# A change to a kernel

A Trainium2 kernel in raw Bass. Each change is traced through the code before it is run; then its result is given, and at the end why.

## The inputs

The reference program's inputs, by name, type and shape:

~~~text
L0_attn_x: float32 [2, 4096, 512]
L0_attn_time_maa_x: float32 [512]
L0_attn_time_maa: float32 [4, 1, 1, 512]
L0_attn_maa_w1: float32 [128, 512]
L0_attn_maa_w2: float32 [4, 32, 512]
L0_attn_decay_w1: float32 [64, 512]
L0_attn_decay_w2: float32 [64, 512]
L0_attn_aaa_w1: float32 [16, 512]
L0_attn_aaa_w2: float32 [16, 512]
L0_attn_kkk_w1: float32 [16, 512]
L0_attn_kkk_w2: float32 [16, 512]
L0_attn_gate_w1: float32 [128, 512]
L0_attn_gate_w2: float32 [128, 512]
L0_attn_ma_w1: float32 [16, 512]
L0_attn_ma_w2: float32 [16, 512]
L0_attn_mk_w1: float32 [16, 512]
L0_attn_mk_w2: float32 [16, 512]
L0_attn_time_decay: float32 [512]
L0_attn_time_faaaa: float32 [512]
L0_attn_time_aaaaa: float32 [512]
L0_attn_time_misc_a: float32 [512]
L0_attn_time_misc_k: float32 [512]
L0_attn_Wr: float32 [512, 512]
L0_attn_Wk: float32 [512, 512]
L0_attn_Wv: float32 [512, 512]
L0_attn_Wo: float32 [512, 512]
L0_attn_ln_w: float32 [512]
L0_attn_ln_b: float32 [512]
L0_ffn_weight_q: int8 [512, 512]
L0_ffn_weight_scale: float32 [512]
L0_ffn_bias: float32 [512]
~~~

## The kernel

This version passes the check below. Parts that the changes do not touch are left out, as marked.

~~~python
from contextlib import ExitStack
import concourse.bass as bass
from concourse import mybir
F32 = mybir.dt.float32
BF16 = mybir.dt.bfloat16
I32 = mybir.dt.int32
ALU = mybir.AluOpType
ACT = mybir.ActivationFunctionType
AX = mybir.AxisListType
P = 128
HS = 32
CHUNK = 32
# ... lines 13 to 24 left out
def count(i, per_tile, k):
    return i * per_tile + k
def rwkv_ffn_kernel(nc, a, out):
    B, T, C = a["x"].shape
    KB = C // P
    QH = P // HS
    NC = TB // CHUNK
    G = KB * B * NC
    GS = KB * B
    TOK = B * TB
    W = KB * TOK
    NT = T // TB
    assert TOK == P and W == 512 and C % P == 0
    with ExitStack() as ctx:
# ... lines 39 to 42 left out
        w_r, w_k, w_v, w_o = (sb(f"w_{n}", [P, KB, C]) for n in "rkvo")
        w_ffn_int = sb("w_ffn_int", [P, KB, C, 2], I32)
        w_ffn = sb("w_ffn", [P, KB, C], BF16)
        w_maa1 = sb("w_maa1", [P, KB, P])
        w_maa2 = sb("w_maa2", [P, 4, C])
        w_hwa = sb("w_hwa", [P, KB, P])
        w_hk = sb("w_hk", [P, KB, P])
        w_gate1 = sb("w_gate1", [P, KB, P])
        w2 = sb("w2", [P, 5, C])
        DEC, AAA, MA, KKK, MK = range(5)
        w_gate2 = sb("w_gate2", [P, C])
        maa_x, faaaa, ln_w, ln_b = (sb(n, [P, KB]) for n in ("maa_x", "faaaa", "ln_w", "ln_b"))
        maa = sb("maa", [P, 4, KB])
# ... lines 56 to 62 left out
        head_f = sb("head_f", [P, KB, P])
# ... lines 64 to 75 left out
        xT = sb("xT", [P, KB, B, TB + 1])
        xx = sb("xx", [P, KB, B, TB])
        mix = sb("mix", [P, KB, B, TB])
        lo = sb("lo", [P, TOK])
        XWA, XK, XV, XRG = range(4)
        xm = [sb(f"xm_{n}", [P, KB, B, TB]) for n in ("wa", "k", "v", "rg")]
        hid = [sb(f"hid_{n}", [P, TOK]) for n in ("wa", "k", "g")]
# ... lines 83 to 96 left out
        def in_spare(groups):
            lo_, hi_ = spare_used[0], spare_used[0] + groups * HS
            assert hi_ <= KB * C * 2
# ... lines 100 to 127 left out
        qT = sb("qT", [P, KB, TOK], BF16)
        x2b = sb("x2b", [P, C])
        o_sb = sb("o_sb", [P, C])
        banks = [ctx.enter_context(nc.psum_tensor(f"bank{n}", [P, 512], F32)) for n in range(8)]
        fb, ob, rb = banks[:3], banks[3], banks[4:]
        MIX_BANK = (2, 0, 2, 2)
# ... lines 134 to 137 left out
        (p_xT, p_lo, p_xm, p_hid, p_hg, p_z, p_a, p_ma, p_mk, p_k, p_kkk, p_ss, p_v, p_r) = (
            sem(f"p_{n}") for n in "xT lo xm hid hg z a ma mk k kkk ss v r".split())
        (v_st1, v_xn, v_xx, v_mix, v_xm, v_sigc, v_w, v_cum, v_kk, v_ss, v_kkn, v_a, v_b, v_k1,
# ... lines 141 to 143 left out
        (a_carry, a_xT, a_lo, a_hid, a_hg, a_z, a_sig, a_a, a_ma, a_mk, a_k, a_sq, a_lnsig, a_p, a_pinv,
         a_lnss, a_rn, a_ew, a_v, a_r) = (
            sem(f"a_{n}") for n in
            "carry xT lo hid hg z sig a ma mk k sq lnsig p pinv lnss rn ew v r".split())
        g_rs1, g_xm, g_k2, g_k3, g_k4, g_b0 = (sem(f"g_{n}") for n in "rs1 xm k2 k3 k4 b0".split())
        (p_sb, p_sk, p_p1, p_p2, p_p3, p_t3, p_et, p_t, p_rhs, p_u, p_s, p_g, p_rk) = (
# ... lines 150 to 155 left out
        g_bl, g_kl, g_qk, g_pt, g_et, g_t0, g_sold = (sem(f"g_{n}") for n in "bl kl qk pt et t0 sold".split())
# ... lines 157 to 167 left out
        ] + [
            (w_ffn_int[:].rearrange("p k n two -> p k (n two)"),
             a["weight_q"].bitcast(I32).rearrange("(k p) n -> p k n", p=P)),
            (w_gate2[:], a["gate_w2"]),
# ... lines 172 to 181 left out
        padded_loads = [
# ... lines 183 to 187 left out
            (w2[0:R1, DEC, :], a["decay_w2"]),
            (w2[LIN:LIN + R2, AAA, :], a["aaa_w2"]),
            (w2[LIN + R2:LIN + 2 * R2, MA, :], a["ma_w2"]),
            (w2[0:R2, KKK, :], a["kkk_w2"]),
            (w2[LIN:LIN + R2, MK, :], a["mk_w2"]),
            (w2[ONE_ROW:ONE_ROW + 1, DEC, :], a["time_decay"]),
            (w2[ONE_ROW:ONE_ROW + 1, AAA, :], a["time_aaaaa"]),
            (w2[ONE_ROW:ONE_ROW + 1, MA, :], a["time_misc_a"]),
            (w2[ONE_ROW:ONE_ROW + 1, MK, :], a["time_misc_k"]),
        ] + [(w_maa2[RG * g:RG * (g + 1), g, :], a["maa_w2"][g]) for g in range(4)]
# ... lines 198 to 208 left out
        def pairs(bank):
            return bank[:].rearrange("p (g j t) -> p g j t", j=2, t=CHUNK)
        def singles(bank, n=0):
            return bank[:, n * GH * HS:(n + 1) * GH * HS].rearrange("p (g t) -> p g t", t=HS)
# ... lines 213 to 215 left out
        def step_part(bank, part):
            return bank[:, 0:U_AT].rearrange("p (g j t) -> p g j t", j=3, t=CHUNK)[:, :, part, :]
        def solutions(bank):
            return bank[:, U_AT:].rearrange("p (g t) -> p g t", t=HS)
# ... lines 220 to 259 left out
        def _(pool):
# ... lines 261 to 265 left out
            pool.memset(w_maa2[:], 0.0).then_inc(zeroed, 1)
            pool.memset(w_hwa[:], 0.0).then_inc(zeroed, 1)
            pool.memset(w_hk[:], 0.0).then_inc(zeroed, 1)
            pool.memset(w2[:], 0.0).then_inc(zeroed, 1)
# ... lines 270 to 305 left out
            def mixed_inputs(i, first, last):
                for n in range(first, last + 1):
                    pool.wait_ge(v_xm, count(i, 4, n + 1))
                    add(xm[n][:], xm[n][:], xT[:, :, :, 1:]).then_inc(g_xm, 1)
            def key_gate(i):
# ... lines 311 to 313 left out
                pool.wait_ge(a_k, count(i, 1, 1))
# ... lines 315 to 337 left out
            def bonus(m):
                pool.wait_ge(v_q, count(m, 1, 1))
                mul(qk, aq[:, :, 1, :], kt[:]).then_inc(g_qk, 1)
# ... lines 341 to 356 left out
            def tile_step(i, mix=True, project=True, solve=True, finish=True):
# ... lines 358 to 363 left out
                if solve:
# ... lines 365 to 369 left out
                    bonus(m)
                if project:
                    key_gate(i)
                if finish:
# ... lines 374 to 376 left out
                if mix:
                    mixed_inputs(j, XWA, XK)
# ... lines 379 to 381 left out
                if finish:
                    norm2_rstd(n)
                if mix:
                    mixed_inputs(j, XV, XRG)
                if finish:
# ... lines 387 to 389 left out
            tile_step(-1, project=False, solve=False, finish=False)
            tile_step(0, solve=False, finish=False)
            tile_step(1, finish=False)
# ... lines 393 to 398 left out
        def _(act):
            def run(out_, in_, func, **kw):
                return nc.scalar.activation(out_, in_, func, **kw)
            def front_transposed(i):
# ... lines 403 to 407 left out
                run(xT[:, :, :, 1:], fb[0][:].rearrange("p (k b t) -> p k b t", k=KB, b=B),
                    ACT.Copy).then_inc(a_xT, 1)
            def low_rank(i):
                act.wait_ge(p_lo, count(i, 1, 1))
                run(lo[:], fb[1][:, 0:TOK], ACT.Tanh).then_inc(a_lo, 1)
            def hidden(i, n):
                act.wait_ge(p_hid, count(i, 2, n + 1))
                bank = fb[n]
                run(hid[n][0:LIN, :], bank[0:LIN, 0:TOK], ACT.Tanh)
                run(hid[n][LIN:, :], bank[LIN:, 0:TOK], ACT.Identity, bias=one_row[LIN:, :]).then_inc(a_hid, 1)
            def gate_hidden(i):
                act.wait_ge(p_hg, count(i, 1, 1))
                run(hid[2][:], fb[1][:, 0:TOK], ACT.Tanh).then_inc(a_hg, 1)
            def keys(i):
                act.wait_ge(p_k, count(i, 1, 1))
                act.wait_ge(g_k4, count(i, 1, 0))
                run(kraw[:], fb[0][:], ACT.Copy).then_inc(a_k, 1)
            def decay_gate(i):
                act.wait_ge(p_z, count(i, 1, 1))
                run(z[:], fb[2][:], ACT.Copy).then_inc(a_z, 1)
                run(sig[:], fb[2][:], ACT.Sigmoid).then_inc(a_sig, 1)
            def squares(i):
                act.wait_ge(v_kk, count(i, 1, 1))
                run(sq[:], kk[:], ACT.Square).then_inc(a_sq, 1)
            def a_gate(i):
                act.wait_ge(p_a, count(i, 1, 1))
                act.wait_ge(v_b, count(i, 1, 0))
                run(ga[:], fb[0][:], ACT.Sigmoid).then_inc(a_a, 1)
            def ma_gate(i):
                act.wait_ge(p_ma, count(i, 1, 1))
                run(gma[:], fb[1][:], ACT.Sigmoid).then_inc(a_ma, 1)
            def mk_gate(i):
                act.wait_ge(p_mk, count(i, 1, 1))
                run(gmk[:], fb[0][:], ACT.Sigmoid).then_inc(a_mk, 1)
# ... lines 442 to 457 left out
            def queries(i):
                act.wait_ge(p_r, count(i, 1, 1))
                act.wait_ge(v_q, count(i, 1, 0))
                run(r_raw, fb[1][:].rearrange("p (g t) -> p g t", t=CHUNK), ACT.Copy).then_inc(a_r, 1)
            def values(i):
                act.wait_ge(p_v, count(i, 1, 1))
                act.wait_ge(v_kept, count(i, 1, 0))
                run(val[:], fb[2][:], ACT.Copy).then_inc(a_v, 1)
# ... lines 466 to 468 left out
            def power1(m, h):
                act.wait_ge(p_p1, count(m, 2, h + 1))
                run(pw[:, half(h), 0, :], singles(rb[h]), ACT.Copy).then_inc(a_p1, 1)
# ... lines 472 to 475 left out
                act.wait_ge(p_u, count(m, STEPS, step(c, h)))
                run(u_sb[:, step_half(h)], solutions(step_bank(c, h)), ACT.Copy).then_inc(a_u, 1)
            def outputs(m, c, h):
                act.wait_ge(v_snew, count(m, STEPS, step(c, h)))
                act.wait_ge(p_yc, count(m, 1, 0))
                run(y_sb[:].rearrange("p (g c t) -> p g c t", c=NC, t=CHUNK)[:, step_half(h), c, :],
                    step_part(step_bank(c, h), OUT), ACT.Copy).then_inc(a_y, 1)
            def output_gate(m):
                act.wait_ge(p_g, count(m, 1, 1))
                act.wait_ge(v_yg, count(m, 1, 0))
                run(gate[:], fb[0][:], ACT.Copy).then_inc(a_g, 1)
            def centred(n):
                act.wait_ge(p_yc, count(n, 1, 1))
                run(ysq[:], ob[:], ACT.Square).then_inc(a_ysq, 1)
                run(yc[:], ob[:], ACT.Copy).then_inc(a_yc, 1)
            def log_variance(n):
                act.wait_ge(p_var, count(n, 1, 1))
                run(gn_rstd[:], ob[:], ACT.Ln, bias=gn_eps[:]).then_inc(a_lnv, 1)
            def inverse_deviation(n):
                act.wait_ge(a_lnv, count(n, 1, 1))
                run(gn_rstd[:], gn_rstd[:], ACT.Exp, scale=-0.5).then_inc(a_rstd, 1)
            def quantised(n):
                act.wait_ge(p_qT, count(n, 1, 1))
                run(qT[:], ob[:].bitcast(BF16)[:, 0:W].rearrange("p (k t) -> p k t", k=KB),
                    ACT.Copy).then_inc(a_qT, 1)
            def tile_step(i, mix=True, project=True, solve=True, finish=True):
                j, m, n = i + 1, i - 1, i - 2
                if finish:
                    centred(n)
                if project:
                    keys(i)
                if solve:
                    power1(m, 0)
                if project:
                    squares(i)
                if solve:
                    power1(m, 1)
                if project:
                    decay_gate(i)
                    a_gate(i)
                if solve:
                    power(m, 0, p_p2, a_p2)
                if project:
                    ma_gate(i)
                if solve:
                    power(m, 1, p_p2, a_p2)
                if project:
                    mk_gate(i)
                if solve:
                    power(m, 0, p_p3, a_p3)
                if finish:
                    log_variance(n)
                if project:
                    logarithms(i)
                if solve:
                    power(m, 1, p_p3, a_p3)
                if finish:
                    inverse_deviation(n)
                if project:
                    queries(i)
                    exponentials(i)
                    key_decay(i)
                if solve:
                    cross(m, 0)
                    cross(m, 1)
                if project:
                    values(i)
                if mix:
                    front_transposed(j)
                    low_rank(j)
                if solve:
                    for h in range(2):
                        solution(m, 0, h)
                    output_gate(m)
                    for h in range(2):
                        outputs(m, 0, h)
                if project:
                    gate_hidden(i)
                if solve:
                    for h in range(2):
# ... lines 556 to 558 left out
                if mix:
                    for h in range(2):
                        hidden(j, h)
                if finish:
# ... lines 563 to 565 left out
            tile_step(-1, project=False, solve=False, finish=False)
            tile_step(0, solve=False, finish=False)
            tile_step(1, finish=False)
# ... lines 569 to 574 left out
        def _(dve):
# ... lines 576 to 588 left out
            def normalised(i):
                dve.wait_ge(g_rs1, count(i, 1, 1))
                dve.wait_ge(p_xT, count(i, 1, 0))
                V.tensor_scalar(xn[:], xin[:], mv1[:, 0:1], rs1[:, 1:2], ALU.subtract,
                                ALU.mult).then_inc(v_xn, 1)
            def shift_mix(i):
# ... lines 595 to 597 left out
                for k in range(KB):
# ... lines 599 to 601 left out
            def mixed_inputs(i, first, last):
                for n in range(first, last + 1):
                    dve.wait_ge(p_xm, count(i, 4, n + 1))
                    g = (1, 2, 3, 0)[n]
                    bank = fb[MIX_BANK[n]]
                    for k in range(KB):
                        ins = V.scalar_tensor_tensor(
                            xm[n][:, k], bank[:, k * TOK:(k + 1) * TOK].rearrange("p (b t) -> p b t", b=B),
                            maa[:, g, k:k + 1], xx[:, k], ALU.add, ALU.mult)
                    ins.then_inc(v_xm, 1)
            def removal_keys(i):
                dve.wait_ge(p_kkk, count(i, 1, 1))
                dve.wait_ge(a_k, count(i, 1, 1))
                tt(kk[:], fb[1][:], kraw[:], ALU.add).then_inc(v_kk, 1)
            def decay_sums(i):
                dve.wait_ge(a_sig, count(i, 1, 1))
                V.tensor_scalar(lnsig[:], sig[:], SIG_FLOOR, None, ALU.max).then_inc(v_sigc, 1)
                V.tensor_tensor_scan(cum[:], chunk_reset[:], sig[:], 0.0, ALU.mult, ALU.add).then_inc(v_cum, 1)
            def key_norm(i):
                dve.wait_ge(p_ss, count(i, 1, 1))
                V.tensor_scalar(rn[:], fb[2][:], KK_FLOOR, None, ALU.max).then_inc(v_ss, 1)
# ... lines 623 to 632 left out
            def removal_directions(i):
                dve.wait_ge(a_rn, count(i, 1, 1))
                dve.wait_ge(v_kk, count(i, 1, 1))
# ... lines 636 to 651 left out
            def token_major_values(m):
                dve.wait_ge(a_v, count(m, 1, 1))
# ... lines 654 to 660 left out
            def masked(out_, bank, mask):
                return tt(out_.rearrange("p g j t -> p g (j t)"),
                          bank[:].rearrange("p (g j) -> p g j", j=2 * CHUNK),
# ... lines 664 to 695 left out
            def bonus(m):
                dve.wait_ge(p_rk, count(m, 1, 1))
                dve.wait_ge(g_z3, count(m, 1, 0))
                tt(by_chunk(rkv), by_chunk(fb[1]), val_kept, ALU.mult).then_inc(v_rkv, 1)
            def head_norm(n):
# ... lines 701 to 703 left out
                for k in range(KB):
# ... lines 705 to 722 left out
                V.tensor_scalar(rs2[:, 0:1], mv2[:, 1:2], LN_EPS, None, ALU.add).then_inc(v_st2, 1)
            def quantise(n):
                dve.wait_ge(g_rs2, count(n, 1, 1))
                V.tensor_scalar(x2n[:], xres[:], mv2[:, 0:1], rs2[:, 1:2], ALU.subtract, ALU.mult).then_inc(v_x2n, 1)
                dve.wait_ge(v_x2n, count(n, 1, 1))
                V.tensor_reduce(qs[:, 0:1], x2n[:], AX.X, ALU.max, apply_absolute_value=True).then_inc(v_qs, 1)
                dve.wait_ge(v_qs, count(n, 3, 1))
                V.tensor_scalar(qs[:, 1:2], qs[:, 0:1], Q_EPS, 1.0 / 127.0, ALU.max, ALU.mult).then_inc(v_qs, 1)
                dve.wait_ge(v_qs, count(n, 3, 2))
                V.reciprocal(qs[:, 2:3], qs[:, 1:2]).then_inc(v_qs, 1)
                dve.wait_ge(v_qs, count(n, 3, 3))
                V.tensor_scalar(x2n[:], x2n[:], qs[:, 2:3], ROUND, ALU.mult, ALU.add).then_inc(v_q1, 1)
                dve.wait_ge(v_q1, count(n, 1, 1))
                V.tensor_scalar(q_bf[:], x2n[:], ROUND, 127.0, ALU.subtract, ALU.min).then_inc(v_q2, 1)
            def feed_forward(n):
                dve.wait_ge(p_ffn, count(n, 1, 1))
                V.scalar_tensor_tensor(o_sb[:], ob[:], qs[:, 1:2], ffn_scale[:], ALU.mult,
                                       ALU.mult).then_inc(v_ffn, 1)
            def tile_step(i, mix=True, project=True, solve=True, finish=True):
                j, m, n = i + 1, i - 1, i - 2
                if solve:
                    enter(m)
                    scores_b(m, 0)
                    token_major_values(m)
                    scores_b(m, 1)
                if mix:
                    norm_input(j)
                if solve:
                    scores_k(m, 0)
                if project:
                    removal_keys(i)
                if solve:
                    scores_k(m, 1)
                    transpose_power(m, 0, a_p1, v_p1T)
                if mix:
                    normalised(j)
                if solve:
                    transpose_power(m, 1, a_p1, v_p1T)
                if project:
                    decay_sums(i)
                    key_gate(i)
                if solve:
                    token_major_keys(m)
                    transpose_power(m, 0, a_p2, v_p2T)
                    add_power(m, 0, v_t1)
                if project:
                    key_norm(i)
                if solve:
                    transpose_power(m, 1, a_p2, v_p2T)
                    add_power(m, 1, v_t1)
                    transpose_power(m, 0, a_p3, v_p3T)
                    add_power(m, 0, v_t2)
                if project:
                    key_decay(i)
                if solve:
                    transpose_power(m, 1, a_p3, v_p3T)
                    add_power(m, 1, v_t2)
                    half_inverse(m, 0)
                if finish:
                    head_norm(n)
                if solve:
                    half_inverse(m, 1)
                if project:
                    removal_directions(i)
                if mix:
                    shift_mix(j)
                if solve:
                    inverse(m, 0)
                if finish:
                    gate_heads(n)
                if mix:
                    mixed_inputs(j, XWA, XWA)
                if solve:
                    inverse(m, 1)
                    right_hand_sides(m, 0, 0)
                    bonus(m)
                    right_hand_sides(m, 0, 1)
                if mix:
                    mixed_inputs(j, XK, XK)
                if solve:
                    update_state(m, 0, 0)
                if mix:
                    mixed_inputs(j, XV, XV)
                if finish:
# ... lines 807 to 811 left out
                if mix:
                    mixed_inputs(j, XRG, XRG)
                if finish:
# ... lines 815 to 817 left out
                if solve:
                    for h in range(2):
                        update_state(m, 1, h)
                if finish:
                    feed_forward(n)
            dve.wait_ge(loaded, ALL_LOADED)
            dve.wait_ge(const_done, 1)
            V.tensor_copy(w_ffn[:], w_ffn_int[:, :, :, 0])
            for k in range(KB):
                V.tensor_scalar(head_f[:, k, :], head_ones[:], faaaa[:, k:k + 1], None, ALU.mult)
            V.tensor_scalar(head_avg[:], head_ones[:], 1.0 / HS, None, ALU.mult).then_inc(dve_const, 1)
            dve.wait_ge(dve_const, 1)
            tt(head_center[:], ident[:], head_avg[:], ALU.subtract).then_inc(const_done, 1)
            tile_step(-1, project=False, solve=False, finish=False)
            tile_step(0, solve=False, finish=False)
            tile_step(1, finish=False)
            with dve.Fori(2, NT - 1) as i:
                tile_step(i)
            tile_step(NT - 1, mix=False)
            tile_step(NT, mix=False, project=False)
            tile_step(NT + 1, mix=False, project=False, solve=False)
        @block.tensor
        def _(pe):
            mm = nc.tensor.matmul
            def full(bank, weights, x, blocks, n=TOK):
                for o in blocks:
                    for k in range(KB):
# ... lines 845 to 852 stand in the diff
            def systems(groups):
                return [(n, g, quad(h)) for n, g in groups for h in range(QH)]
            def half_systems(h):
                return systems([(n, GH * h + n) for n in range(GH)])
            def part_systems(h, part):
                return half_systems(h)[part * GH * QH // 2:(part + 1) * GH * QH // 2]
            def step_systems(c, h):
                return systems([(j, (SH * h + j) * NC + c) for j in range(SH)])
            def hold():
                pe.sem_inc(pe_turns, 1)
            def transposed_input(i):
                pe.wait_ge(v_xn, count(i, 1, 1))
                pe.wait_ge(a_mk, count(i, 1, 0))
                for k in range(KB):
                    ins = nc.tensor.transpose(fb[0][:, k * TOK:(k + 1) * TOK], xn[:, k * P:(k + 1) * P], ident[:])
                ins.then_inc(p_xT, 1)
            def low_rank(i):
# ... lines 870 to 884 stand in the diff
                if n == 1:
                    pe.wait_ge(a_hg, count(i, 1, 0))
                full(fb[n], w, x, [0]).then_inc(p_hid, 1)
            def keys(i, blocks):
                if blocks[0] == 0:
                    pe.wait_ge(a_hid, count(i, 2, 1))
                    pe.wait_ge(g_xm, count(i, 4, XK + 1))
# ... lines 892 to 916 stand in the diff
                    pe.wait_ge(a_ma, count(i, 1, 1))
                ins = full(fb[1], w_r, xm[XRG], blocks)
                if blocks[-1] == KB - 1:
                    ins.then_inc(p_r, 1)
            def gate_hidden(i):
                pe.wait_ge(v_rkv, count(i, 1, 0))
                full(fb[1], w_gate1, xm[XRG], [0]).then_inc(p_hg, 1)
            def values(i, blocks):
                if blocks[0] == 0:
                    pe.wait_ge(g_xm, count(i, 4, XV + 1))
                    pe.wait_ge(v_ss, count(i, 1, 1))
# ... lines 928 to 943 stand in the diff
                             aq[q, g].rearrange("p j t -> p (j t)"), start=True, stop=True)
                return ins
            def scores_b(m, h, part):
                if h == 0 and part == 0:
                    pe.wait_ge(v_q, count(m, 1, 1))
                    pe.wait_ge(a_y, count(m, STEPS, 0))
                    hold()
                ins = scores(rb[h], h, part, bt)
                if part == 1:
                    ins.then_inc(p_sb, 1)
            def scores_k(m, h, part):
                if h == 0 and part == 0:
                    pe.wait_ge(v_k, count(m, 1, 1))
                    hold()
                ins = scores(rb[2 + h], h, part, kt)
                if part == 1:
                    ins.then_inc(p_sk, 1)
            def power1(m, h):
                pe.wait_ge(g_pt, count(m, 2, h + 1))
                pe.wait_ge(v_pm, count(m, 2, h + 1))
                hold()
                for n, g, q in half_systems(h):
                    ins = mm(rb[h][q, HS * n:HS * n + HS], pt[q, g, :], pm[q, g, 0, :], start=True, stop=True)
                ins.then_inc(p_p1, 1)
            def square_and_apply(m, h, part, transposed, inverse_so_far, done):
                if part == 0:
                    pe.wait_ge(transposed, count(m, 2, h + 1))
# ... lines 971 to 1001 left out
            def from_values(m, c, h):
                bank = step_bank(c, h)
# ... lines 1004 to 1009 left out
                for j, g, q in step_systems(c, h):
                    mm(bank[q, 3 * CHUNK * j:3 * CHUNK * (j + 1)], vT[q, g, :], km[q, g].rearrange("p j t -> p (j t)"),
                       start=(j == 0), stop=False, skip_group_check=True)
            def from_state(m, c, h):
                bank, old = step_bank(c, h), state[c % 2]
                pe.wait_ge(v_state, count(m, STEPS, step(c, h)))
                hold()
                for j, g, q in step_systems(c, h):
                    ins = mm(bank[q, 3 * CHUNK * j:3 * CHUNK * j + 2 * CHUNK], old[q, SH * h + j, :],
                             aq[q, g].rearrange("p j t -> p (j t)"), start=False, stop=False, skip_group_check=True)
                ins.then_inc(p_rhs, 1)
            def solve_step(m, c, h):
                bank = step_bank(c, h)
                pe.wait_ge(v_t, count(m, 2, h + 1))
                pe.wait_ge(v_rhs, count(m, STEPS, step(c, h)))
                hold()
                for j, g, q in step_systems(c, h):
                    ins = mm(bank[q, U_AT + HS * j:U_AT + HS * (j + 1)], pw[q, g, 1, :], rhs_sb[q, SH * h + j, :],
                             start=False, stop=True, skip_group_check=True)
                ins.then_inc(p_u, 1)
            def from_solutions(m, c, h):
                bank = step_bank(c, h)
                if c == 0 and h == 0:
                    pe.wait_ge(v_blT, count(m, 1, 1))
                pe.wait_ge(a_u, count(m, STEPS, step(c, h)))
                hold()
                for j, g, q in step_systems(c, h):
                    ins = mm(bank[q, 3 * CHUNK * j + CHUNK:3 * CHUNK * (j + 1)], u_sb[q, SH * h + j, :],
                             pm[q, g, 1:3].rearrange("p j t -> p (j t)"), start=False, stop=True,
                             skip_group_check=True)
                ins.then_inc(p_s, 1)
            def centre_heads(n):
                pe.wait_ge(a_y, count(n, STEPS, STEPS))
                pe.wait_ge(v_ffn, count(n, 1, 0))
                mm(ob[:], head_center[:], y_sb[:], start=True, stop=True).then_inc(p_yc, 1)
            def head_variance(n):
                pe.wait_ge(a_yc, count(n, 1, 1))
                mm(ob[:], head_avg[:], ysq[:], start=True, stop=True).then_inc(p_var, 1)
            def project_out(n, blocks):
                if blocks[0] == 0:
                    pe.wait_ge(v_yg, count(n, 1, 1))
                for k in blocks:
                    ins = mm(ob[:], yc[:, k * TOK:(k + 1) * TOK], w_o[:, k, :], start=(k == 0), stop=(k == KB - 1))
                if blocks[-1] == KB - 1:
                    ins.then_inc(p_o, 1)
            def quantised(n):
                pe.wait_ge(v_q2, count(n, 1, 1))
                for k in range(KB):
                    ins = nc.tensor.transpose(ob[:].bitcast(BF16)[:, k * TOK:(k + 1) * TOK],
                                              q_bf[:, k * P:(k + 1) * P], ident_bf[:])
                ins.then_inc(p_qT, 1)
            def feed_forward(n):
                pe.wait_ge(a_qT, count(n, 1, 1))
                for k in range(KB):
                    ins = mm(ob[:], qT[:, k, :], w_ffn[:, k, :], start=(k == 0), stop=(k == KB - 1))
# ... lines 1065 to 1216 stand in the diff
            tile_step(-1, project=False, solve=False, finish=False)
            tile_step(0, solve=False, finish=False)
            tile_step(1, finish=False)
            with pe.Fori(2, NT - 1) as i:
                tile_step(i)
            tile_step(NT - 1, mix=False)
            tile_step(NT, mix=False, project=False)
            tile_step(NT + 1, mix=False, project=False, solve=False)
def kernel(**inputs):
    import numpy as np
    import concourse.bacc as bacc
    from concourse.bass_utils import run_bass_kernel_spmd
    def turned(v):
        return np.ascontiguousarray(np.asarray(v).T)
    def by_channel(v):
        v = np.asarray(v)
        v = v.reshape(*v.shape[:-1], v.shape[-1] // P, P)
        return np.ascontiguousarray(np.moveaxis(v, -1, 0))
    given = {n.removeprefix("L0_attn_").removeprefix("L0_ffn_"): np.asarray(v) for n, v in inputs.items()}
    laid = {}
    for n, v in given.items():
        if n in ("maa_w1", "decay_w1", "aaa_w1", "kkk_w1", "gate_w1", "ma_w1", "mk_w1", "Wr", "Wk", "Wv", "Wo",
                 "weight_q"):
            v = turned(v)
        elif n == "time_maa":
            v = by_channel(v.reshape(4, -1))
        elif n in ("time_maa_x", "time_faaaa", "ln_w", "ln_b"):
            v = by_channel(v)
# ... lines 1245 to 1256 left out
~~~

## The check

Each version is built for the chip and then run in the instruction-level simulator with its race detector on. The run must end, and the outputs must be finite and agree with the reference within bounds. A version can fail by a data race, a semaphore race, a deadlock, NaN or inf, wrong values, a read of memory that it has not written, or a refusal by the build. The simulator fills memory that was never written with NaN and refuses most reads of bytes that still belong to an earlier tile.

## Change 1, to the kernel above

~~~diff
--- before.py
+++ after.py
@@ -845,8 +845,8 @@
                         ins = mm(bank[:, o * n:(o + 1) * n], weights[:, k, o * P:(o + 1) * P],
                                  x[:, k].rearrange("p b t -> p (b t)"), start=(k == 0), stop=(k == KB - 1))
                 return ins
-            def second(bank, weights, hidden):
-                for o in range(KB):
+            def second(bank, weights, hidden, blocks):
+                for o in blocks:
                     ins = mm(bank[:, o * TOK:(o + 1) * TOK], weights[:, o * P:(o + 1) * P], hidden[:],
                              start=True, stop=True)
                 return ins
@@ -870,15 +870,18 @@
                 pe.wait_ge(v_mix, count(i, 1, 1))
                 pe.wait_ge(a_r, count(i, 1, 0))
                 full(fb[1], w_maa1, mix, [0]).then_inc(p_lo, 1)
-            def mixed_input(i, n):
-                if n == XWA:
-                    pe.wait_ge(a_lo, count(i, 1, 1))
-                    pe.wait_ge(a_v, count(i, 1, 0))
-                if n == XV:
-                    pe.wait_ge(v_xm, count(i, 4, XWA + 1))
-                if n == XRG:
-                    pe.wait_ge(v_xm, count(i, 4, XV + 1))
-                second(fb[MIX_BANK[n]], w_maa2[:, (1, 2, 3, 0)[n], :], lo).then_inc(p_xm, 1)
+            def mixed_input(i, n, blocks):
+                if blocks[0] == 0:
+                    if n == XWA:
+                        pe.wait_ge(a_lo, count(i, 1, 1))
+                        pe.wait_ge(a_v, count(i, 1, 0))
+                    if n == XV:
+                        pe.wait_ge(v_xm, count(i, 4, XWA + 1))
+                    if n == XRG:
+                        pe.wait_ge(v_xm, count(i, 4, XV + 1))
+                ins = second(fb[MIX_BANK[n]], w_maa2[:, (1, 2, 3, 0)[n], :], lo, blocks)
+                if blocks[-1] == KB - 1:
+                    ins.then_inc(p_xm, 1)
             def hidden(i, n):
                 x, w = ((xm[XWA], w_hwa), (xm[XK], w_hk))[n]
                 pe.wait_ge(g_xm, count(i, 4, n + 1))
@@ -892,25 +895,40 @@
                 ins = full(fb[0], w_k, xm[XK], blocks)
                 if blocks[-1] == KB - 1:
                     ins.then_inc(p_k, 1)
-            def removal_keys(i):
-                pe.wait_ge(a_hid, count(i, 2, 2))
-                second(fb[1], w2[:, KKK, :], hid[1]).then_inc(p_kkk, 1)
-            def decay_gate(i):
-                pe.wait_ge(v_xm, count(i, 4, XRG + 1))
-                second(fb[2], w2[:, DEC, :], hid[0]).then_inc(p_z, 1)
-            def a_gate(i):
-                pe.wait_ge(a_k, count(i, 1, 1))
-                second(fb[0], w2[:, AAA, :], hid[0]).then_inc(p_a, 1)
-            def ma_gate(i):
-                pe.wait_ge(v_kk, count(i, 1, 1))
-                second(fb[1], w2[:, MA, :], hid[0]).then_inc(p_ma, 1)
+            def removal_keys(i, blocks):
+                if blocks[0] == 0:
+                    pe.wait_ge(a_hid, count(i, 2, 2))
+                ins = second(fb[1], w2[:, KKK, :], hid[1], blocks)
+                if blocks[-1] == KB - 1:
+                    ins.then_inc(p_kkk, 1)
+            def decay_gate(i, blocks):
+                if blocks[0] == 0:
+                    pe.wait_ge(v_xm, count(i, 4, XRG + 1))
+                ins = second(fb[2], w2[:, DEC, :], hid[0], blocks)
+                if blocks[-1] == KB - 1:
+                    ins.then_inc(p_z, 1)
+            def a_gate(i, blocks):
+                if blocks[0] == 0:
+                    pe.wait_ge(a_k, count(i, 1, 1))
+                ins = second(fb[0], w2[:, AAA, :], hid[0], blocks)
+                if blocks[-1] == KB - 1:
+                    ins.then_inc(p_a, 1)
+            def ma_gate(i, blocks):
+                if blocks[0] == 0:
+                    pe.wait_ge(v_kk, count(i, 1, 1))
+                ins = second(fb[1], w2[:, MA, :], hid[0], blocks)
+                if blocks[-1] == KB - 1:
+                    ins.then_inc(p_ma, 1)
             def key_norm(i):
                 pe.wait_ge(a_sq, count(i, 1, 1))
                 pe.wait_ge(a_sig, count(i, 1, 1))
                 mm(fb[2][:], head_ones[:], sq[:], start=True, stop=True).then_inc(p_ss, 1)
-            def mk_gate(i):
-                pe.wait_ge(a_a, count(i, 1, 1))
-                second(fb[0], w2[:, MK, :], hid[1]).then_inc(p_mk, 1)
+            def mk_gate(i, blocks):
+                if blocks[0] == 0:
+                    pe.wait_ge(a_a, count(i, 1, 1))
+                ins = second(fb[0], w2[:, MK, :], hid[1], blocks)
+                if blocks[-1] == KB - 1:
+                    ins.then_inc(p_mk, 1)
             def queries(i, blocks):
                 if blocks[0] == 0:
                     pe.wait_ge(g_xm, count(i, 4, XRG + 1))
@@ -928,16 +946,21 @@
                 ins = full(fb[2], w_v, xm[XV], blocks)
                 if blocks[-1] == KB - 1:
                     ins.then_inc(p_v, 1)
-            def bonus(m):
-                pe.wait_ge(g_qk, count(m, 1, 1))
-                for k in range(KB):
+            def bonus(m, blocks):
+                if blocks[0] == 0:
+                    pe.wait_ge(g_qk, count(m, 1, 1))
+                for k in blocks:
                     ins = mm(fb[1][:, k * TOK:(k + 1) * TOK], head_f[:, k, :],
                              qk[:, k * B * NC:(k + 1) * B * NC].rearrange("p g t -> p (g t)"),
                              start=True, stop=True)
-                ins.then_inc(p_rk, 1)
-            def output_gate(m):
-                pe.wait_ge(a_hg, count(m, 1, 1))
-                second(fb[0], w_gate2, hid[2]).then_inc(p_g, 1)
+                if blocks[-1] == KB - 1:
+                    ins.then_inc(p_rk, 1)
+            def output_gate(m, blocks):
+                if blocks[0] == 0:
+                    pe.wait_ge(a_hg, count(m, 1, 1))
+                ins = second(fb[0], w_gate2, hid[2], blocks)
+                if blocks[-1] == KB - 1:
+                    ins.then_inc(p_g, 1)
             def scores(bank, h, part, keys_):
                 for n, g, q in part_systems(h, part):
                     ins = mm(bank[q, 64 * n:64 * n + 64], keys_[q, g, :],
@@ -1065,152 +1088,163 @@
                 ins.then_inc(p_ffn, 1)
             def tile_step(i, mix=True, project=True, solve=True, finish=True):
                 j, m, n = i + 1, i - 1, i - 2
+                if project:
+                    keys(i, [0])
+                    keys(i, [1])
+                    keys(i, [2])
+                    keys(i, [3])
                 if solve:
                     scores_b(m, 0, 0)
-                if project:
-                    keys(i, [0])
+                if finish:
+                    centre_heads(n)
                 if solve:
                     scores_b(m, 0, 1)
-                if finish:
-                    centre_heads(n)
+                if project:
+                    removal_keys,(i, [0, 1])
                 if solve:
                     scores_b(m, 1, 0)
+                if project:
+                    removal_keys,(i, [2, 3])
+                if solve:
                     scores_b(m, 1, 1)
                 if project:
-                    keys(i, [1])
+                    decay_gate,(i, [0, 1])
+                    decay_gate,(i, [2, 3])
                 if solve:
                     scores_k(m, 0, 0)
-                if project:
-                    keys(i, [2])
-                if solve:
                     scores_k(m, 0, 1)
-                if project:
-                    keys(i, [3])
+                if finish:
+                    head_variance(n)
                 if solve:
                     scores_k(m, 1, 0)
                 if project:
-                    removal_keys(i)
+                    a_gate,(i, [0, 1])
+                    a_gate,(i, [2, 3])
                 if solve:
                     scores_k(m, 1, 1)
                 if project:
-                    decay_gate(i)
+                    ma_gate,(i, [0, 1])
                 if solve:
                     power1(m, 0)
-                if finish:
-                    head_variance(n)
+                if project:
+                    ma_gate,(i, [2, 3])
+                    key_norm(i)
                 if solve:
                     power1(m, 1)
                 if project:
-                    a_gate(i)
+                    mk_gate,(i, [0, 1])
                 if solve:
                     power2(m, 0, 0)
                 if project:
-                    ma_gate(i)
+                    mk_gate,(i, [2, 3])
                 if solve:
                     power2(m, 0, 1)
                 if project:
-                    key_norm(i)
+                    queries(i, [0])
                 if solve:
                     power2(m, 1, 0)
+                if project:
+                    queries(i, [1])
+                if solve:
                     power2(m, 1, 1)
-                if project:
-                    mk_gate(i)
-                if solve:
                     power3(m, 0, 0)
                 if project:
-                    queries(i, [0])
+                    queries(i, [2])
                 if solve:
                     power3(m, 0, 1)
                 if project:
-                    queries(i, [1])
+                    queries(i, [3])
                 if solve:
                     power3(m, 1, 0)
                 if project:
-                    queries(i, [2])
+                    values(i, [0])
                 if solve:
                     power3(m, 1, 1)
                     half_inverse(m, 0)
                 if project:
-                    queries(i, [3])
-                    values(i, [0])
+                    values(i, [1])
                 if solve:
                     half_inverse(m, 1)
                 if project:
-                    values(i, [1])
+                    values(i, [2])
                 if solve:
                     cross(m, 0)
                 if project:
-                    values(i, [2])
+                    values(i, [3])
                 if solve:
                     cross(m, 1)
-                if project:
-                    values(i, [3])
                 if mix:
                     transposed_input(j)
+                    low_rank(j)
                 if solve:
                     from_values(m, 0, 0)
                 if mix:
-                    low_rank(j)
+                    mixed_input(j, XWA, [0, 1])
                 if solve:
                     inverse(m, 0)
                 if mix:
-                    mixed_input(j, XWA)
+                    mixed_input(j, XWA, [2, 3])
+                    mixed_input(j, XK, [0, 1])
                 if solve:
                     from_values(m, 0, 1)
                 if mix:
-                    mixed_input(j, XK)
-                if solve:
+                    mixed_input(j, XK, [2, 3])
+                if solve:
+                    bonus,(m, [0, 1])
                     inverse(m, 1)
-                    bonus(m)
+                    bonus,(m, [2, 3])
+                if finish:
+                    project_out(n, [0])
+                if solve:
                     from_state(m, 0, 0)
-                if finish:
-                    project_out(n, [0])
-                if solve:
                     from_state(m, 0, 1)
                 if finish:
                     project_out(n, [1])
                 if solve:
                     from_values(m, 1, 0)
                 if mix:
-                    mixed_input(j, XV)
+                    mixed_input(j, XV, [0, 1])
+                    mixed_input(j, XV, [2, 3])
                 if solve:
                     solve_step(m, 0, 0)
+                    solve_step(m, 0, 1)
                 if finish:
                     project_out(n, [2])
                 if solve:
-                    solve_step(m, 0, 1)
                     from_values(m, 1, 1)
                 if finish:
                     project_out(n, [3])
+                if solve:
+                    from_solutions(m, 0, 0)
                 if mix:
                     pe.wait_ge(v_xm, count(j, 4, XK + 1))
                 if solve:
-                    from_solutions(m, 0, 0)
-                    output_gate(m)
+                    output_gate,(m, [0, 1])
                     from_solutions(m, 0, 1)
+                    output_gate,(m, [2, 3])
+                    from_state(m, 1, 0)
                 if project:
                     gate_hidden(i)
                 if solve:
-                    from_state(m, 1, 0)
-                if mix:
-                    mixed_input(j, XRG)
-                if solve:
                     from_state(m, 1, 1)
+                if mix:
+                    mixed_input(j, XRG, [0, 1])
+                if solve:
+                    solve_step(m, 1, 0)
+                if mix:
+                    mixed_input(j, XRG, [2, 3])
+                if solve:
                     pe.wait_ge(a_g, count(m, 1, 1))
-                    solve_step(m, 1, 0)
+                    solve_step(m, 1, 1)
                 if mix:
                     hidden(j, 0)
                 if solve:
-                    solve_step(m, 1, 1)
+                    from_solutions(m, 1, 0)
+                    from_solutions(m, 1, 1)
                 if mix:
                     hidden(j, 1)
-                if solve:
-                    from_solutions(m, 1, 0)
                 if finish:
                     quantised(n)
-                if solve:
-                    from_solutions(m, 1, 1)
-                if finish:
                     feed_forward(n)
             pe.wait_ge(loaded, ALL_LOADED)
             pe.wait_ge(const_done, 2)
~~~

### Trace

1. Hunks in order.
 - `second` gains `blocks`. It touches the column blocks of one bank.
 - `mixed_input(i, n, blocks)`: its waits now sit under `blocks[0] == 0`, and `p_xm` is incremented on the block `KB - 1`.
 - `removal_keys`, `decay_gate`, `a_gate`, `ma_gate` and `mk_gate` are split the same way. Banks fb[1], fb[2], fb[0], fb[1], fb[0]; semaphores p_kkk, p_z, p_a, p_ma, p_mk.
 - `bonus` (fb[1], p_rk) and `output_gate` (fb[0], p_g) are split the same way.
 - The PE `tile_step` is reordered. `keys` moves to the front, `low_rank` before `from_values(m, 0, 0)`, and `solve_step`, `from_state` and `from_solutions` shift. The split calls are written in two forms: `mixed_input(j, XWA, [0, 1])`, and `removal_keys,(i, [0, 1])` with a comma after the name.

2. Size of KB. `W = KB * TOK`, with `TOK == P` (128) and `W == 512`, so KB = 4. Blocks [0, 1] and [2, 3] cover 0 to 3. The condition `blocks[0] == 0` holds only in the first half, and `blocks[-1] == KB - 1` only in the second. A pair of real calls gives one set of waits and one increment, as before. `keys(i, [0])` to `keys(i, [3])` do likewise for p_k.

3. The split `second` writes each block with `start=True, stop=True`. Could the start flag of the second half damage the first half in the same bank? By the Trainium skill's PSUM page, the first matmul's flag clears bits over the zero region, not data. No block is accumulated onto later, so the first half's data stays. Nothing fails there.

4. What does `removal_keys,(i, [0, 1])` do? In Python this statement is an expression: a tuple whose first element is the function object `removal_keys` and whose second is `(i, [0, 1])`. It parses, is evaluated and is thrown away. There is no call, so the function body does not run, no `pe.wait_ge(a_hid, count(i, 2, 2))` is emitted, no matmul into fb[1] is emitted, and `ins.then_inc(p_kkk, 1)` is never traced.

5. Which other statements have this form? `decay_gate,(...)`, `a_gate,(...)`, `ma_gate,(...)`, `mk_gate,(...)`, `bonus,(...)` and `output_gate,(...)`, both halves of each. Hence on PE nothing increments p_kkk, p_z, p_a, p_ma, p_mk, p_rk or p_g through these functions. Does another printed line increment them? The printed PE code has `then_inc(p_kkk, 1)` only in `removal_keys`, and likewise for the others. The omitted PE range 971 to 1001 falls between `square_and_apply` and `from_values`, functions of the solve. In the version before, `removal_keys` alone supplied one p_kkk increment per tile.

6. Trace of `tile_step(-1, project=False, solve=False, finish=False)`, so j = 0. PE runs `transposed_input(0)`: it waits v_xn >= 1, and a_mk >= count(0, 1, 0) = 0, which holds at once. Then `low_rank(0)` waits v_mix >= 1 and a_r >= 0. `mixed_input(0, XWA, [0, 1])` waits a_lo >= 1 and a_v >= 0, and its second half increments p_xm to 1. XK writes fb[0] and sets p_xm to 2.
 Was fb[0] free for XK? The wait on a_lo follows v_mix, and the ScalarE evacuation of xT from fb[0] incremented a_xT earlier in ScalarE's in-order queue: `front_transposed(j)` stands before `low_rank(j)`. The mix itself is also made from xT. The order relative to XK is as before.

7. Rest of that trip. XV is `MIX_BANK[2]` = 2 and waits v_xm >= 1, so DVE has read XWA from bank 2. The line `pe.wait_ge(v_xm, count(j, 4, XK + 1))` gives 2, before anything reuses fb[0]. XRG waits v_xm >= 3. `hidden(0, 0)` then waits g_xm >= 1 and writes fb[0]; `hidden(0, 1)` waits g_xm >= 2 and a_hg >= 0 and writes fb[1]. Every printed producer here is a real call, so the trip ends.

8. Trace of `tile_step(0, solve=False, finish=False)`, with i = 0. PE emits `keys(0, [0])`: waits a_hid >= 1 and g_xm >= 2. ScalarE raised a_hid to 1 after reading fb[0] in `hidden(0, 0)`, so overwriting fb[0] is ordered. After block 3, p_k = 1. ScalarE `keys(0)` waits p_k >= 1, copies kraw, and a_k = 1.

9. The next real PE call with project is `key_norm(0)`, because the six gate lines between emit nothing. It begins with `pe.wait_ge(a_sq, count(i, 1, 1))`, that is a_sq >= 1.
 - a_sq comes from ScalarE `squares(0)`, which first has `act.wait_ge(v_kk, count(i, 1, 1))`, v_kk >= 1.
 - v_kk comes from DVE `removal_keys(0)`, which first has `dve.wait_ge(p_kkk, count(i, 1, 1))`, p_kkk >= 1.
 - p_kkk stays at 0 by step 4.

 DVE, ScalarE and PE all stop at these waits for ever.

10. Can another engine release them? Pool's `key_gate(0)` waits a_k >= 1 and may run part of its work, but its printed lines increment g_ semaphores. Some of Pool's lines are left out; a PE semaphore raised there would have doubled the count in the version before. None is taken to exist.

11. Could something fail before the stop? Uncomputed banks would be read by `a_gate` or `decay_gate` on ScalarE, but both come after `squares(0)` in its queue and wait p_z or p_a, also never raised. So nothing unwritten is read. The PE writes to fb[0] in `keys(0)` are ordered by a_hid. No bank conflict arises before the stop.

12. Could the build refuse it? `second(..., blocks)` is called with four arguments everywhere it is printed. No name is undefined, since the tuples name existing functions and i or m. No operand shape changed.

13. The reordering of the solve part does not matter before this: the first solve comes at `tile_step(1)`, which PE, ScalarE and DVE never reach. `low_rank(1)` in tile 0 comes after `key_norm(0)` and is not reached either.

14. Weighing. The missing calls are certain on every schedule and bite in tile 0: DVE waits for p_kkk >= 1 with no producer, ScalarE for v_kk, PE for a_sq. Any hazard of the new order in the solve would come later. The forecast is a run that never ends, a deadlock.

Verdict before the run: it deadlocks (chance of passing: 2 in 100).

### Result

The version deadlocked.

~~~text
DeadlockException: Deadlock detected!
simulate(): machine quiescent with 10 timeline(s) still parked — deadlock:
  The program has branches, so an instruction said to be still to come may never run.
  Core 0: DVE is stuck at I-1064 (EventSemaphore, just before kernel.py:578): p_kkk (Sem119) is 0 and must be >= 1. Nothing found on this core adds to it.
  Core 0: ACT is stuck at I-600 (Activation, kernel.py:401): v_kk (Sem131) is 0 and must be >= 1. DVE I-1065 (TensorTensor, kernel.py:578) would add 1, but comes 1 instruction after I-1064, where DVE is stuck; 3 more instructions would add to it.
  Core 0: SP is stuck at I-94 (DMACopy, kernel.py:228): v_xn (Sem124) is 1 and must be >= 2. DVE I-1068 (TensorScalarPtr, kernel.py:592) would add 1, but comes 3 instructions after I-1064, where DVE is stuck; 2 more instructions would add to it.
  Core 0: PL is stuck at I-336 (TensorTensor, kernel.py:312): v_k1 (Sem136) is 0 and must be >= 1. DVE I-1074 (TensorScalarPtr, kernel.py:626) would add 1, but comes 7 instructions after I-1064, where DVE is stuck; 3 more instructions would add to it.
  Core 0: PE is stuck at I-1863 (EventSemaphore, just before kernel.py:925): a_sq (Sem151) is 0 and must be >= 
~~~

## Trying a fix

Steps 4, 5 and 9 found it: DVE's line has p_kkk at 0 with nothing adding; ACT waits v_kk, PE a_sq (its line is cut). All fourteen comma statements need calls. key_norm(i) must also follow power1(m, 1), which ACT awaits before raising a_sig.

~~~diff
--- before.py
+++ after.py
@@ -1101,14 +1101,14 @@
                     scores_b(m, 0, 1)
                 if project:
-                    removal_keys,(i, [0, 1])
+                    removal_keys(i, [0, 1])
                 if solve:
                     scores_b(m, 1, 0)
                 if project:
-                    removal_keys,(i, [2, 3])
+                    removal_keys(i, [2, 3])
                 if solve:
                     scores_b(m, 1, 1)
                 if project:
-                    decay_gate,(i, [0, 1])
-                    decay_gate,(i, [2, 3])
+                    decay_gate(i, [0, 1])
+                    decay_gate(i, [2, 3])
                 if solve:
                     scores_k(m, 0, 0)
@@ -1119,23 +1119,23 @@
                     scores_k(m, 1, 0)
                 if project:
-                    a_gate,(i, [0, 1])
-                    a_gate,(i, [2, 3])
+                    a_gate(i, [0, 1])
+                    a_gate(i, [2, 3])
                 if solve:
                     scores_k(m, 1, 1)
                 if project:
-                    ma_gate,(i, [0, 1])
+                    ma_gate(i, [0, 1])
                 if solve:
                     power1(m, 0)
                 if project:
-                    ma_gate,(i, [2, 3])
+                    ma_gate(i, [2, 3])
+                if solve:
+                    power1(m, 1)
+                if project:
                     key_norm(i)
-                if solve:
-                    power1(m, 1)
-                if project:
-                    mk_gate,(i, [0, 1])
+                    mk_gate(i, [0, 1])
                 if solve:
                     power2(m, 0, 0)
                 if project:
-                    mk_gate,(i, [2, 3])
+                    mk_gate(i, [2, 3])
                 if solve:
                     power2(m, 0, 1)
@@ -1191,7 +1191,7 @@
                     mixed_input(j, XK, [2, 3])
                 if solve:
-                    bonus,(m, [0, 1])
+                    bonus(m, [0, 1])
                     inverse(m, 1)
-                    bonus,(m, [2, 3])
+                    bonus(m, [2, 3])
                 if finish:
                     project_out(n, [0])
@@ -1220,7 +1220,7 @@
                     pe.wait_ge(v_xm, count(j, 4, XK + 1))
                 if solve:
-                    output_gate,(m, [0, 1])
+                    output_gate(m, [0, 1])
                     from_solutions(m, 0, 1)
-                    output_gate,(m, [2, 3])
+                    output_gate(m, [2, 3])
                     from_state(m, 1, 0)
                 if project:
~~~

Each pair of calls now gives one increment per tile. In tile_step(1), ScalarE runs power1(m, 1) before decay_gate(i), so the moved key_norm(i) breaks the p_p1 and a_sig cycle that the first stop hid. The main remaining risk is left-out waits: from_state(m, 1, 1) now precedes XRG and likely needs update_state(m, 0, 1) before DVE reads XRG. The printed banks appear ordered, so a pass is likely. Chance of passing: 82 in 100.

The patched version passed the check.

The pass confirms that the calls and the moved `key_norm(i)` suffice together. The patch cures: it restores the missing work and keeps the split. It gives up the change's place for `key_norm(i)` ahead of `power1(m, 1)`. By the printed code, ScalarE's `decay_gate(i)` ahead of its own `power1(m, 1)` would be another place to mend. No run tested the move alone, and the patched version was not run on a chip. The forecast's `update_state(m, 0, 1)` placement was a guess at left-out lines.

## Why change 1 failed

The deciding rule comes from the code and Python: naming a function without calling it traces nothing. Before the change, each of the seven functions was called plainly, and that call supplied its wait, matmuls and increment.

By the printed code there is a second fault, which the first stop kept out of reach: an in-order queue must not wait for an event that lies behind its own later work. In `tile_step(1, finish=False)`, i = 1 and m = 0. PE's `key_norm(i)` waits for a_sig >= 2. ScalarE raises a_sig in `decay_gate(i)`, after its own `power1(m, 1)`, which waits for p_p1 >= 2, and PE raises p_p1 to 2 only in the `power1(m, 1)` that now stood after `key_norm(i)`. Before the change, `key_norm(i)` came after both `power1` calls. No run shows this cycle.

A chip would hang too (not run), since the Trainium skill's page on debugging hangs lists unsatisfiable semaphore waits as a cause of hangs.

The trace in hindsight. The forecast was right, and by the real cause. Steps 4 and 9 decided it.

Step 10 is false where it says of `key_gate(0)` "its printed lines increment g_ semaphores": the printed part of `key_gate` shows only `pool.wait_ge(a_k, count(i, 1, 1))` and no increment. Pool's other printed lines increment g_xm, g_qk and `zeroed`, none of them a PE semaphore. Step 9 speaks of six gate lines before `key_norm(0)`; with the two `removal_keys` lines, eight discarded statements stand there.

Step 10 also rested on left-out Pool lines, and step 5 on left-out PE lines: 971 to 1001, and also 1004 to 1009, which it does not name. The message settles both for p_kkk. For p_z, p_a, p_ma, p_mk, p_rk and p_g no run shows a missing producer, because the run stopped earlier. The patched version calls all of their functions.

Steps 13 and 14 left the new order in the solve unexamined, which was enough for the verdict but not for a repair: the wait on a_sig ahead of `power1(m, 1)` lies there.

To carry over. When a change rewrites many call sites while splitting and reordering work, check that each statement still calls its function, that every semaphore another engine waits on still has an emitted increment, and that no moved wait stands ahead of work on which its own producer depends.
